# A change to a kernel

A Trainium2 kernel in raw Bass for eight cores. Each change is traced through the code before it is run; then its result is given, and at the end why.

## The inputs

From the reference program:

~~~python
kernel_name = 'mk_seq_postln_d1_jaxref_1024_1702a1'
def setup_inputs(seed: int = 0):
    np.random.seed(seed)
    _w = jnp.asarray
    def _L0_attn_setup():
        import jax, jax.numpy as jnp
        import numpy as np
        NUM_HEADS = 16
        key = jax.random.key(seed)
        ks = jax.random.split(key, 5)
        B, L, D = (2, 2048, 1024)
        x = jax.random.normal(ks[0], (B, L, D), dtype=jnp.float32)
        s = 1.0 / np.sqrt(D)
        Wqkv_w = jax.random.normal(ks[1], (3 * D, D), dtype=jnp.float32) * s
        Wqkv_b = jax.random.normal(ks[2], (3 * D,), dtype=jnp.float32) * 0.01
        out_w = jax.random.normal(ks[3], (D, D), dtype=jnp.float32) * s
        out_b = jax.random.normal(ks[4], (D,), dtype=jnp.float32) * 0.01
        return {'x': x, 'Wqkv_w': Wqkv_w, 'Wqkv_b': Wqkv_b, 'out_w': out_w, 'out_b': out_b}
    _L0_attn_in = _L0_attn_setup()
    def _L0_ffn_setup():
        import jax, jax.numpy as jnp
        import numpy as np
        DIM = 1024
        HIDDEN = 3072
        SCALE = 1.0 / 127.0
        def _dequant(w_int, dtype):
            return w_int.astype(dtype) * jnp.asarray(SCALE, dtype)
        key = jax.random.key(seed)
        k_x, k_g, k_u, k_d = jax.random.split(key, 4)
        x = jax.random.normal(k_x, (4, 2048, DIM), dtype=jnp.float32)
        w_gate = jax.random.randint(k_g, (HIDDEN, DIM), -127, 128, dtype=jnp.int32)
        w_up = jax.random.randint(k_u, (HIDDEN, DIM), -127, 128, dtype=jnp.int32)
        w_down = jax.random.randint(k_d, (DIM, HIDDEN), -127, 128, dtype=jnp.int32)
        return {'x': x, 'w_gate': w_gate, 'w_up': w_up, 'w_down': w_down}
    _L0_ffn_in = _L0_ffn_setup()
    _d = {
        "L0_attn_x": _L0_attn_in["x"],
        "L0_attn_Wqkv_w": _L0_attn_in["Wqkv_w"],
        "L0_attn_Wqkv_b": _L0_attn_in["Wqkv_b"],
        "L0_attn_out_w": _L0_attn_in["out_w"],
        "L0_attn_out_b": _L0_attn_in["out_b"],
        "L0_ffn_w_gate": _L0_ffn_in["w_gate"],
        "L0_ffn_w_up": _L0_ffn_in["w_up"],
        "L0_ffn_w_down": _L0_ffn_in["w_down"],
    }
    _x0 = _d["L0_attn_x"]
    _d["L0_attn_x"] = jax.random.normal(jax.random.fold_in(jax.random.key(seed), 1), (16, 2048, 1024), dtype=_x0.dtype)
    del _x0
    return _d
~~~

## The kernel

This version passes the check below.

~~~python
import contextlib
import numpy as np
import concourse.bass as bass
import concourse.mybir as mybir
from concourse.bass_utils import run_bass_kernel_spmd
F32 = mybir.dt.float32
BF16 = mybir.dt.bfloat16
I32 = mybir.dt.int32
AF = mybir.ActivationFunctionType
ALU = mybir.AluOpType
P = 128
D = 1024
DC = D // P
H3 = 3072
H3C = H3 // P
HEADS = 16
L = 2048
SEQS = 2
CHUNKS = SEQS * L // P
TILES = CHUNKS // 4
SCALE_K = 0.125
SQ = 1.0 / 127.0
EPS = 1e-5
SC, YO, ST, TR = 2, 4, 6, 7
SEMAPHORES = (
    "const", "cols", "bias", "wo", "xf0", "xf1", "xr0", "xr1", "tm0", "tm1", "fm0", "fm1",
    "wqk0", "wqk1", "wqk2", "wqk3", "wqk4", "wqk5", "wqk6", "wqk7", "wv0", "wv1",
    "cv2", "cv3", "cv4", "cv5", "cvd",
    "pair0", "pair1", "pair2", "pair3", "pair4", "pair5",
    "wd0", "wd1", "wd2", "wd3", "wd4", "wd5", "wd6",
    "lf0", "lf1", "lt0", "lt1", "lt2", "lt3", "out0", "out1", "out2",
    "proj", "kev", "qev", "vev", "kscale", "sc", "mask", "y", "yev", "S", "Sev", "kT", "ktev",
    "op", "xob", "res", "sq", "mean", "var", "sqrt", "rstd", "ln", "x1T", "x1ev",
    "g", "u", "silu", "h", "dn",
)
def at_slot(h):
    return 8 * (h // 8) + 4 * (h % 2) + (h % 8) // 2
def s_evacs(G):
    return G - G // 16
def gu_bank(f, hc):
    if f == 0 and hc < 12:
        return 0
    return 4 * (f % 2) + 2 * (hc % 2)
def dn_bank(f, cc):
    side = f % 2 if cc >= 2 else 1 - f % 2
    return 4 * side + 2 * (cc % 2)
WD_LOADS = [(0, 4), (4, 8), (8, 12), (12, 16), (16, 19), (19, 21), (21, 24)]
WD_OF = [i for i, (a, b) in enumerate(WD_LOADS) for _ in range(a, b)]
def build_core_program():
    nc = bass.Bass("TRN2", target_bir_lowering=False, dynamic_dma_scratch_size=8192)
    x_h = nc.dram_tensor("x", [SEQS * L, D], F32, kind="ExternalInput").ap()
    xT_h = nc.dram_tensor("xT", [TILES, P, DC, 512], F32, kind="ExternalInput").ap()
    wqk_h = nc.dram_tensor("wqk", [8, P, DC * 256], F32, kind="ExternalInput").ap()
    wv_h = nc.dram_tensor("wv", [2, P, DC * 512], F32, kind="ExternalInput").ap()
    cols_h = nc.dram_tensor("cols", [P, 16], F32, kind="ExternalInput").ap()
    vb_h = nc.dram_tensor("vb", [1, D], F32, kind="ExternalInput").ap()
    wo_h = nc.dram_tensor("wo", [P, DC * D], F32, kind="ExternalInput").ap()
    ob_h = nc.dram_tensor("ob", [1, D], F32, kind="ExternalInput").ap()
    wgu_h = nc.dram_tensor("wgu", [6, P, 8192], I32, kind="ExternalInput").ap()
    wd_h = nc.dram_tensor("wd", [P, H3C * D], I32, kind="ExternalInput").ap()
    out_h = nc.dram_tensor("out", [SEQS * L, D], F32, kind="ExternalOutput").ap()
    wgu_scr = nc.dram_tensor("wgu_scr", [4, P, 8192], BF16, kind="Internal").ap()
    wd_scr = nc.dram_tensor("wd_scr", [P, H3C * D], BF16, kind="Internal").ap()
    x1t_scr = nc.dram_tensor("x1t_scr", [CHUNKS, P, D], BF16, kind="Internal").ap()
    x1f_scr = nc.dram_tensor("x1f_scr", [CHUNKS, P, D], BF16, kind="Internal").ap()
    probe = nc.alloc_sbuf_tensor("_base_probe", [P, 4], F32)
    top = [nc.lookup_mloc(probe).addr]
    def put(name, shape, dtype, offset):
        return nc.alloc_sbuf_tensor_at(name, shape, dtype, offset=offset)
    def at(name, shape, dtype):
        o = (top[0] + 63) // 64 * 64
        n = 1
        for s in shape[1:]:
            n *= s
        top[0] = o + n * mybir.dt.size(dtype)
        return put(name, shape, dtype, o), o
    wqk, base = at("wqk_bf", [P, 8, DC, 256], BF16)
    wv, _ = at("wv_bf", [P, 2, DC, 512], BF16)
    pairs = [None, None]
    pairs += [put("wgu%d" % j, [P, 2, DC, 512], BF16, base + 16384 * (j - 2)) for j in (2, 3, 4)]
    pairs[0], _ = at("wgu0", [P, 2, DC, 512], BF16)
    pairs[1], _ = at("wgu1", [P, 2, DC, 512], BF16)
    wo, base = at("wo_bf", [P, DC, D], BF16)
    pairs.append(put("wgu5", [P, 2, DC, 512], BF16, base))
    qk0, h_base = at("qk0", [P, 16, 512], BF16)
    v0, _ = at("v0", [P, 4, D], BF16)
    h_fm = put("h_fm", [P, H3C, 512], BF16, h_base)
    v1, wd_base = at("v1", [P, 4, D], BF16)
    qk1, _ = at("qk1", [P, 16, 512], BF16)
    at_sb, _ = at("at_sb", [P, 2, HEADS, P], BF16)
    k_tm, _ = at("k_tm", [P, 2, D], BF16)
    y_fm, _ = at("y_fm", [P, DC, P], BF16)
    x1f, _ = at("x1f", [P, 2, D], BF16)
    S_sb, _ = at("S_sb", [P, 512], BF16)
    vb_bc, _ = at("vb_bc", [P, D], BF16)
    ob_bc, _ = at("ob_bc", [P, D], BF16)
    top[0] = wd_base + H3C * D * 2
    wd = put("wd_bf", [P, H3C, D], BF16, wd_base)
    qk, v = (qk0, qk1), (v0, v1)
    x_fm, base = at("x_fm", [P, 2, DC, 512], BF16)
    x1_fm = put("x1_fm", [P, 2, 4, DC, P], BF16, base)
    h1f, _ = at("h1f", [P, 3, D], F32)
    xr, base = at("xr", [P, 2, D], F32)
    x1_in = put("x1_in", [P, 4, D], BF16, base)
    x1_tm, _ = at("x1_tm", [P, 2, D], BF16)
    silu_s, _ = at("silu_s", [P, 2, 512], BF16)
    sqs, _ = at("sqs", [P, D], BF16)
    ident, _ = at("ident", [P, P], BF16)
    mask, _ = at("mask", [P, P], BF16)
    cols, _ = at("cols_sb", [P, 16], F32)
    ones, _ = at("ones", [1, P], BF16)
    zeros, _ = at("zeros", [1, 512], BF16)
    eps, _ = at("eps", [P, 1], F32)
    stats, _ = at("stats", [P, 3, 8], F32)
    assert top[0] <= 229376, top[0]
    ps = nc.alloc_psum_tensor("ps", [P, 8, 512], F32)
    tr = ps[:, TR, :].bitcast(BF16)
    mask8 = mask[:].unsqueeze(1).to_broadcast([P, 8, P])
    def two(b):
        return ps[:, b:b + 2, :].rearrange("p a n -> p (a n)")
    with contextlib.ExitStack() as ctx:
        sem = {n: ctx.enter_context(nc.semaphore(n)) for n in SEMAPHORES}
        block = ctx.enter_context(nc.Block())
        @block.tensor
        def _(e):
            def projection(T, idx):
                b = idx % 2
                if idx == 0:
                    e.wait_ge(sem["xf%d" % (T % 2)], 16 * (T // 2 + 1))
                if T > 0 and idx < 2:
                    e.wait_ge(sem["vev"], 8 * T - 1 + idx)
                if idx < 16:
                    i = idx // 2
                    oc = i if b else 8 + i
                    if idx >= 2:
                        e.wait_ge(sem["qev" if b else "kev"], 8 * T + i)
                    if T == 0 and i % 2 == 0:
                        e.wait_ge(sem["wqk%d" % (oc // 2)], 16)
                    for kc in range(DC):
                        ins = e.matmul(ps[:, b, :], wqk[:, oc // 2, kc, (oc % 2) * P:(oc % 2 + 1) * P],
                                       x_fm[:, T % 2, kc, :], start=(kc == 0), stop=(kc == DC - 1))
                else:
                    s, n2 = (idx - 16) // 2, idx % 2
                    if idx < 18:
                        e.wait_ge(sem["qev" if b else "kev"], 8 * T + 8)
                        if T == 0:
                            e.wait_ge(sem["wv%d" % n2], 16)
                    else:
                        e.wait_ge(sem["vev"], 8 * T + idx - 17)
                    for kc in range(DC):
                        ins = e.matmul(ps[:, b, :], x_fm[:, T % 2, kc, s * P:(s + 1) * P],
                                       wv[:, n2, kc, :], start=(kc == 0), stop=(kc == DC - 1))
                ins.then_inc(sem["proj"], 1)
            def gate(f, hc):
                n = 24 * f + hc
                b = gu_bank(f, hc)
                if hc == 0:
                    e.wait_ge(sem["lf%d" % (f % 2)], 16 * (f // 2 + 1))
                if f == 0 and hc % 4 == 0:
                    e.wait_ge(sem["pair%d" % (hc // 4)], 16)
                if f == 0 and hc == 0:
                    e.wait_ge(sem["vev"], 8 * TILES - 1)
                elif f == 0 and hc <= 12:
                    e.wait_ge(sem["silu"], hc)
                elif f == 0 and hc == 13:
                    e.wait_ge(sem["mask"], 2 * CHUNKS)
                elif hc < 2:
                    e.wait_ge(sem["res"], CHUNKS + 4 * (f - 1) + hc + 1)
                else:
                    e.wait_ge(sem["silu"], n - 1)
                for kc in range(DC):
                    ins = e.matmul(ps[:, b, :], pairs[hc // 4][:, 0, kc, (hc % 4) * P:(hc % 4 + 1) * P],
                                   x1_fm[:, f % 2, :, kc, :], start=(kc == 0), stop=(kc == DC - 1))
                ins.then_inc(sem["g"], 1)
            def up(f, hc):
                n = 24 * f + hc
                b = gu_bank(f, hc) + 1
                if f == 0 and hc == 0:
                    e.wait_ge(sem["vev"], 8 * TILES)
                elif f == 0 and hc <= 12:
                    e.wait_ge(sem["h"], hc)
                elif hc >= 2 and not (f == 0 and hc == 13):
                    e.wait_ge(sem["h"], n - 1)
                for kc in range(DC):
                    ins = e.matmul(ps[:, b, :], pairs[hc // 4][:, 1, kc, (hc % 4) * P:(hc % 4 + 1) * P],
                                   x1_fm[:, f % 2, :, kc, :], start=(kc == 0), stop=(kc == DC - 1))
                ins.then_inc(sem["u"], 1)
            def fill(G, k):
                T, idx = G // 4, 6 * (G % 4) + k
                if T < TILES - 1:
                    projection(T + 1, idx)
                elif idx % 2 == 0:
                    gate(0, idx // 2)
                else:
                    up(0, idx // 2)
            def scores(G, half):
                T, c = G // 4, G % 4
                if c == 0 and half == 0:
                    e.wait_ge(sem["kev"], 8 * T + 8)
                    e.wait_ge(sem["qev"], 8 * T + 8)
                if 2 * G + half > 0:
                    e.wait_ge(sem["mask"], 2 * G + half)
                for h in range(8 * half, 8 * half + 8):
                    r0, q = 64 * (h % 2), (h % 8) // 2
                    ins = e.matmul(ps[:, SC + h % 2, q * P:(q + 1) * P],
                                   qk[T % 2][r0:r0 + 64, 8 + h // 2, c * P:(c + 1) * P],
                                   qk[T % 2][r0:r0 + 64, h // 2, c * P:(c + 1) * P],
                                   start=(q == 0), stop=(q == 3), skip_group_check=True)
                ins.then_inc(sem["sc"], 1)
            def attend(G):
                T, c, g = G // 4, G % 4, G % 16
                e.wait_ge(sem["mask"], 2 * G + 2)
                e.wait_ge(sem["vev"], 8 * T + 2 * c + 2)
                if G > 0:
                    e.wait_ge(sem["res"], G)
                for h in range(HEADS):
                    r0, pair = 64 * (h % 2), h // 2
                    ins = e.matmul(ps[r0:r0 + 64, YO + pair // 4, (pair % 4) * P:(pair % 4 + 1) * P],
                                   v[T % 2][:, c, h * 64:(h + 1) * 64], at_sb[:, G % 2, at_slot(h), :],
                                   start=(pair % 4 == 0), stop=(g == 0), skip_group_check=True)
                if g > 0:
                    e.wait_ge(sem["Sev"], s_evacs(G))
                    for h in range(HEADS):
                        r0, pair = 64 * (h % 2), h // 2
                        ins = e.matmul(ps[r0:r0 + 64, YO + pair // 4, (pair % 4) * P:(pair % 4 + 1) * P],
                                       S_sb[r0:r0 + 64, pair * 64:(pair + 1) * 64],
                                       qk[T % 2][r0:r0 + 64, pair, c * P:(c + 1) * P],
                                       start=False, stop=True, skip_group_check=True)
                ins.then_inc(sem["y"], 1)
            def update_state(G):
                T, c, g = G // 4, G % 4, G % 16
                if g == 15:
                    return
                e.wait_ge(sem["ktev"], G + 1)
                if g == 0:
                    if G > 0:
                        e.wait_ge(sem["Sev"], s_evacs(G - 1))
                    e.matmul(ps[:, ST, :], ones[0:1, :], zeros[0:1, :], start=True, stop=True,
                             skip_group_check=True)
                for h in range(HEADS):
                    r0, pair = 64 * (h % 2), h // 2
                    ins = e.matmul(ps[r0:r0 + 64, ST, pair * 64:(pair + 1) * 64],
                                   k_tm[:, G % 2, h * 64:(h + 1) * 64], v[T % 2][:, c, h * 64:(h + 1) * 64],
                                   start=False, stop=(g == 14), skip_group_check=True)
                ins.then_inc(sem["S"], 1)
            def out_projection(G):
                e.wait_ge(sem["yev"], G + 1)
                if G == 0:
                    e.wait_ge(sem["wo"], 16)
                for n2 in range(2):
                    for kc in range(DC):
                        ins = e.matmul(ps[:, YO + n2, :], y_fm[:, kc, :], wo[:, kc, n2 * 512:(n2 + 1) * 512],
                                       start=(kc == 0), stop=(kc == DC - 1))
                ins.then_inc(sem["op"], 1)
            def k_transposes(G):
                T, c = G // 4, G % 4
                if c == 0:
                    e.wait_ge(sem["kev"], 8 * T + 8)
                if G > 2:
                    e.wait_ge(sem["x1ev"], G - 2)
                for fc in range(DC):
                    ins = e.transpose(tr[:, fc * P:(fc + 1) * P], qk[T % 2][:, 8 + fc, c * P:(c + 1) * P], ident[:])
                ins.then_inc(sem["kT"], 1)
            def x1_transposes(G):
                e.wait_ge(sem["ln"], G + 1)
                e.wait_ge(sem["ktev"], min(G + 3, CHUNKS))
                if G > 0:
                    e.wait_ge(sem["x1ev"], G)
                for fc in range(DC):
                    ins = e.transpose(tr[:, fc * P:(fc + 1) * P], x1_tm[:, G % 2, fc * P:(fc + 1) * P], ident[:])
                ins.then_inc(sem["x1T"], 1)
            def down(f, cc):
                b = dn_bank(f, cc)
                n = CHUNKS + 4 * f + cc
                if cc >= 2:
                    e.wait_ge(sem["h"], 24 * f + 21 + cc)
                elif f > 0:
                    e.wait_ge(sem["res"], n - 1)
                elif cc == 0:
                    e.wait_ge(sem["res"], CHUNKS)
                else:
                    e.wait_ge(sem["x1ev"], CHUNKS)
                    e.wait_ge(sem["Sev"], s_evacs(CHUNKS - 1))
                for hc in range(H3C):
                    if cc == 0:
                        e.wait_ge(sem["h"], 24 * f + hc + 1)
                        if f == 0:
                            e.wait_ge(sem["wd%d" % WD_OF[hc]], 16)
                    for n2 in range(2):
                        ins = e.matmul(ps[:, b + n2, :], h_fm[:, hc, cc * P:(cc + 1) * P],
                                       wd[:, hc, n2 * 512:(n2 + 1) * 512],
                                       start=(hc == 0), stop=(hc == H3C - 1))
                ins.then_inc(sem["dn"], 1)
            e.wait_ge(sem["const"], 7)
            for idx in range(24):
                projection(0, idx)
                if idx == 18:
                    scores(0, 0)
                if idx == 20:
                    scores(0, 1)
                if idx == 22:
                    k_transposes(0)
            for G in range(CHUNKS):
                more = G + 1 < CHUNKS
                if more:
                    scores(G + 1, 0)
                fill(G, 0)
                attend(G)
                update_state(G)
                fill(G, 1)
                if more:
                    scores(G + 1, 1)
                fill(G, 2)
                out_projection(G)
                if more:
                    k_transposes(G + 1)
                fill(G, 3)
                if G > 0:
                    x1_transposes(G - 1)
                fill(G, 4)
                fill(G, 5)
            for hc in range(12, H3C):
                gate(0, hc)
                up(0, hc)
                if hc == 13:
                    x1_transposes(CHUNKS - 1)
            for f in range(TILES):
                for hc in range(H3C if f else 0):
                    gate(f, hc)
                    up(f, hc)
                for cc in range(4):
                    down(f, cc)
        @block.vector
        def _(e):
            def q_evacuation(T, i):
                e.wait_ge(sem["proj"], 24 * T + 2 * i + 2)
                e.tensor_scalar(qk[T % 2][:, i, :], ps[:, 1, :], 1.0, cols[:, i:i + 1],
                                ALU.mult, ALU.add).then_inc(sem["qev"], 1)
            def v_evacuation(T, j):
                e.wait_ge(sem["proj"], 24 * T + 16 + j + 1)
                s, n2 = j // 2, j % 2
                e.tensor_tensor(v[T % 2][:, s, n2 * 512:(n2 + 1) * 512], ps[:, n2, :],
                                vb_bc[:, n2 * 512:(n2 + 1) * 512], ALU.add).then_inc(sem["vev"], 1)
            def hidden(f, hc):
                n = 24 * f + hc
                e.wait_ge(sem["silu"], n + 1)
                e.wait_ge(sem["u"], n + 1)
                e.tensor_tensor(h_fm[:, hc, :], silu_s[:, n % 2, :], ps[:, gu_bank(f, hc) + 1, :],
                                ALU.mult).then_inc(sem["h"], 1)
            def fill(G, k):
                T, idx = G // 4, 6 * (G % 4) + k
                if T == TILES - 1:
                    if idx % 2:
                        hidden(0, idx // 2)
                elif idx >= 16:
                    v_evacuation(T + 1, idx - 16)
                elif idx % 2:
                    q_evacuation(T + 1, idx // 2)
            def causal(G, half):
                e.wait_ge(sem["sc"], 2 * G + half + 1)
                e.tensor_tensor(at_sb[:, G % 2, 8 * half:8 * half + 8, :],
                                ps[:, SC:SC + 2, :].rearrange("p a (b q) -> p (a b) q", q=P),
                                mask8, ALU.mult).then_inc(sem["mask"], 1)
            def residual(G):
                e.wait_ge(sem["op"], G + 1)
                e.wait_ge(sem["xob"], G + 1)
                if G > 2:
                    e.wait_ge(sem["ln"], G - 2)
                e.scalar_tensor_tensor(h1f[:, G % 3, :], two(YO), 1.0, xr[:, G % 2, :], ALU.mult, ALU.add,
                                       accum_out=stats[:, G % 3, 0:1]).then_inc(sem["res"], 1)
            def residual2(f, cc):
                n = CHUNKS + 4 * f + cc
                q = 4 * f + cc
                e.wait_ge(sem["dn"], q + 1)
                e.wait_ge(sem["lt%d" % cc], 16 * (f + 1))
                if q > 2:
                    e.wait_ge(sem["out%d" % (n % 3)], 16 * (q // 3))
                else:
                    e.wait_ge(sem["ln"], n - 2)
                e.scalar_tensor_tensor(h1f[:, n % 3, :], two(dn_bank(f, cc)), SQ * SQ, x1_in[:, cc, :],
                                       ALU.mult, ALU.add,
                                       accum_out=stats[:, n % 3, 0:1]).then_inc(sem["res"], 1)
            def moments(n):
                st = stats[:, n % 3, :]
                e.wait_ge(sem["res"], n + 1)
                e.tensor_scalar_mul(st[:, 2:3], st[:, 0:1], -1.0 / (D * D)).then_inc(sem["mean"], 1)
                e.tensor_scalar_mul(st[:, 3:4], st[:, 0:1], -1.0 / D).then_inc(sem["mean"], 1)
                e.wait_ge(sem["mean"], 2 * n + 2)
                e.wait_ge(sem["sq"], n + 1)
                e.scalar_tensor_tensor(st[:, 4:5], st[:, 0:1], st[:, 2:3], st[:, 1:2],
                                       ALU.mult, ALU.add).then_inc(sem["var"], 1)
            def reciprocal(n):
                e.wait_ge(sem["sqrt"], n + 1)
                e.reciprocal(stats[:, n % 3, 6:7], stats[:, n % 3, 5:6]).then_inc(sem["rstd"], 1)
            def x1_evacuation(G):
                e.wait_ge(sem["x1T"], G + 1)
                if G > 1:
                    e.wait_ge(sem["fm%d" % (G % 2)], 16 * (G // 2))
                e.tensor_copy(x1f[:, G % 2, :], tr).then_inc(sem["x1ev"], 1)
            e.wait_ge(sem["cols"], 16)
            e.tensor_scalar_mul(cols[:, 8:16], cols[:, 8:16], SCALE_K).then_inc(sem["kscale"], 1)
            e.wait_ge(sem["bias"], 32)
            e.wait_ge(sem["const"], 7)
            for idx in range(24):
                if idx >= 16:
                    v_evacuation(0, idx - 16)
                elif idx % 2:
                    q_evacuation(0, idx // 2)
                if idx == 18:
                    causal(0, 0)
                if idx == 20:
                    causal(0, 1)
            for G in range(CHUNKS):
                more = G + 1 < CHUNKS
                if more:
                    causal(G + 1, 0)
                fill(G, 0)
                fill(G, 1)
                if more:
                    causal(G + 1, 1)
                fill(G, 2)
                residual(G)
                fill(G, 3)
                moments(G)
                if G > 0:
                    x1_evacuation(G - 1)
                reciprocal(G)
                fill(G, 4)
                fill(G, 5)
            for f in range(TILES):
                for hc in range(0 if f else 12, H3C):
                    hidden(f, hc)
                    if f == 0 and hc == 13:
                        x1_evacuation(CHUNKS - 1)
                    if f > 0 and hc == 1:
                        reciprocal(CHUNKS + 4 * f - 1)
                for cc in range(4):
                    residual2(f, cc)
                    moments(CHUNKS + 4 * f + cc)
                    if cc < 3 or f == TILES - 1:
                        reciprocal(CHUNKS + 4 * f + cc)
        @block.scalar
        def _(e):
            def k_evacuation(T, i):
                e.wait_ge(sem["proj"], 24 * T + 2 * i + 1)
                e.activation(qk[T % 2][:, 8 + i, :], ps[:, 0, :], AF.Identity, bias=cols[:, 8 + i:9 + i],
                             scale=SCALE_K).then_inc(sem["kev"], 1)
            def silu(f, hc):
                n = 24 * f + hc
                e.wait_ge(sem["g"], n + 1)
                if n > 1:
                    e.wait_ge(sem["h"], n - 1)
                e.activation(silu_s[:, n % 2, :], ps[:, gu_bank(f, hc), :], AF.Silu,
                             scale=SQ).then_inc(sem["silu"], 1)
            def fill(G, k):
                T, idx = G // 4, 6 * (G % 4) + k
                if idx % 2 == 0:
                    if T == TILES - 1:
                        silu(0, idx // 2)
                    elif idx < 16:
                        k_evacuation(T + 1, idx // 2)
            def square(n):
                e.wait_ge(sem["res"], n + 1)
                e.activation(sqs[:], h1f[:, n % 3, :], AF.Square, scale=1.0 / 32.0,
                             accum_out=stats[:, n % 3, 1:2]).then_inc(sem["sq"], 1)
            def root(n):
                e.wait_ge(sem["var"], n + 1)
                e.activation(stats[:, n % 3, 5:6], stats[:, n % 3, 4:5], AF.Sqrt,
                             bias=eps[:]).then_inc(sem["sqrt"], 1)
            def k_tokens(G):
                e.wait_ge(sem["kT"], G + 1)
                e.activation(k_tm[:, G % 2, :], tr, AF.Copy).then_inc(sem["ktev"], 1)
            e.wait_ge(sem["kscale"], 1)
            e.wait_ge(sem["const"], 7)
            for idx in range(0, 16, 2):
                k_evacuation(0, idx // 2)
            k_tokens(0)
            for G in range(CHUNKS):
                fill(G, 0)
                e.wait_ge(sem["y"], G + 1)
                e.activation(y_fm[:].rearrange("p a n -> p (a n)"), two(YO), AF.Copy).then_inc(sem["yev"], 1)
                if (G + 1) % 16 > 0:
                    e.wait_ge(sem["S"], s_evacs(G + 1))
                    e.activation(S_sb[:], ps[:, ST, :], AF.Copy).then_inc(sem["Sev"], 1)
                fill(G, 2)
                if G + 1 < CHUNKS:
                    k_tokens(G + 1)
                square(G)
                root(G)
                fill(G, 4)
            for f in range(TILES):
                for hc in range(0 if f else 12, H3C):
                    silu(f, hc)
                    if f > 0 and hc == 1:
                        root(CHUNKS + 4 * f - 1)
                for cc in range(4):
                    square(CHUNKS + 4 * f + cc)
                    if cc < 3 or f == TILES - 1:
                        root(CHUNKS + 4 * f + cc)
        @block.gpsimd
        def _(e):
            def load_x_fm(T):
                if T > 1:
                    e.wait_ge(sem["proj"], 24 * (T - 1))
                e.dma_start(out=x_fm[:, T % 2, :, :], in_=xT_h[T],
                            max_dma_last_dim=8192).then_inc(sem["xf%d" % (T % 2)], 16)
            def convert(k):
                if k < 16:
                    c = slice((k % 4) * 2048, (k % 4 + 1) * 2048)
                    e.dma_start(out=wgu_scr[k // 4][:, c], in_=wgu_h[2 + k // 4][:, c],
                                max_dma_last_dim=8192).then_inc(sem["cv%d" % (2 + k // 4)], 16)
                elif k < 28:
                    c = slice((k - 16) * 2048, (k - 15) * 2048)
                    e.dma_start(out=wd_scr[:, c], in_=wd_h[:, c],
                                max_dma_last_dim=8192).then_inc(sem["cvd"], 16)
            def add_bias(G):
                e.wait_ge(sem["xr%d" % (G % 2)], 16 * (G // 2 + 1))
                e.tensor_tensor(xr[:, G % 2, :], xr[:, G % 2, :], ob_bc[:], ALU.add).then_inc(sem["xob"], 1)
            def normalise(n, dest):
                st = stats[:, n % 3, :]
                e.wait_ge(sem["rstd"], n + 1)
                e.tensor_scalar(dest, h1f[:, n % 3, :], st[:, 3:4], st[:, 6:7],
                                ALU.add, ALU.mult).then_inc(sem["ln"], 1)
            load_x_fm(0)
            for i in range(4):
                e.dma_start(out=wqk[:, 4 + i, :, :], in_=wqk_h[4 + i],
                            max_dma_last_dim=8192).then_inc(sem["wqk%d" % (4 + i)], 16)
                e.dma_start(out=wqk[:, i, :, :], in_=wqk_h[i],
                            max_dma_last_dim=8192).then_inc(sem["wqk%d" % i], 16)
            e.dma_start(out=vb_bc[:], in_=vb_h.partition_broadcast(P)).then_inc(sem["bias"], 16)
            e.dma_start(out=ob_bc[:], in_=ob_h.partition_broadcast(P)).then_inc(sem["bias"], 16)
            for n2 in range(2):
                e.dma_start(out=wv[:, n2, :, :], in_=wv_h[n2],
                            max_dma_last_dim=8192).then_inc(sem["wv%d" % n2], 16)
            e.memset(ident[:], 0.0).then_inc(sem["const"], 1)
            e.wait_ge(sem["const"], 1)
            e.affine_select(out=ident[:], in_=ident[:], compare_op=ALU.not_equal, fill=1.0, base=0,
                            pattern=[[-1, P]], channel_multiplier=1).then_inc(sem["const"], 1)
            e.memset(mask[:], 1.0).then_inc(sem["const"], 1)
            e.wait_ge(sem["const"], 3)
            e.affine_select(out=mask[:], in_=mask[:], compare_op=ALU.is_ge, fill=0.0, base=0,
                            pattern=[[1, P]], channel_multiplier=-1).then_inc(sem["const"], 1)
            e.memset(ones[:], 1.0).then_inc(sem["const"], 1)
            e.memset(zeros[:], 0.0).then_inc(sem["const"], 1)
            e.memset(eps[:], EPS).then_inc(sem["const"], 1)
            e.dma_start(out=wo[:], in_=wo_h, max_dma_last_dim=8192).then_inc(sem["wo"], 16)
            load_x_fm(1)
            e.wait_ge(sem["bias"], 32)
            add_bias(0)
            for G in range(CHUNKS):
                T = G // 4
                if G + 1 < CHUNKS:
                    add_bias(G + 1)
                if G % 4 == 0 and T + 2 < TILES:
                    load_x_fm(T + 2)
                if G in (1, 2):
                    e.dma_start(out=pairs[G - 1][:].rearrange("p a b c -> p (a b c)"), in_=wgu_h[G - 1],
                                max_dma_last_dim=8192).then_inc(sem["pair%d" % (G - 1)], 16)
                if G >= 3:
                    convert(2 * (G - 3))
                    convert(2 * (G - 3) + 1)
                if G > 1:
                    e.wait_ge(sem["tm%d" % (G % 2)], 16 * (G // 2))
                    e.wait_ge(sem["x1T"], G - 1)
                normalise(G, x1_tm[:, G % 2, :])
            for n in range(CHUNKS, 2 * CHUNKS):
                normalise(n, h1f[:, n % 3, :])
        @block.sync
        def _(e):
            def load_xr(G):
                if G > 1:
                    e.wait_ge(sem["res"], G - 1)
                e.dma_start(out=xr[:, G % 2, :], in_=x_h[G * P:(G + 1) * P, :]).then_inc(sem["xr%d" % (G % 2)], 16)
            def store_x1(G):
                e.wait_ge(sem["ln"], G + 1)
                e.dma_start(out=x1t_scr[G], in_=x1_tm[:, G % 2, :]).then_inc(sem["tm%d" % (G % 2)], 16)
            def store_x1f(G):
                e.wait_ge(sem["x1ev"], G + 1)
                e.dma_start(out=x1f_scr[G], in_=x1f[:, G % 2, :]).then_inc(sem["fm%d" % (G % 2)], 16)
            def load_x1f(f):
                e.wait_ge(sem["fm0"], 16 * (2 * f + 2))
                e.wait_ge(sem["fm1"], 16 * (2 * f + 2))
                if f < 2:
                    e.wait_ge(sem["proj"], 24 * (TILES - 1 + f))
                else:
                    e.wait_ge(sem["u"], 24 * (f - 1))
                e.dma_start(out=x1_fm[:, f % 2, :, :, :].rearrange("p s k t -> p s (k t)"),
                            in_=x1f_scr[4 * f:4 * f + 4].rearrange("s p n -> p s n"),
                            ).then_inc(sem["lf%d" % (f % 2)], 16)
            def load_x1(f, cc):
                n = CHUNKS + 4 * f + cc
                e.wait_ge(sem["tm%d" % (cc % 2)], 16 * (2 * f + cc // 2 + 1))
                if f > 0:
                    e.wait_ge(sem["res"], n - 3)
                e.dma_start(out=x1_in[:, cc, :], in_=x1t_scr[4 * f + cc]).then_inc(sem["lt%d" % cc], 16)
            def load_pair(j):
                e.wait_ge(sem["cv%d" % j], 64)
                e.dma_start(out=pairs[j][:].rearrange("p a b c -> p (a b c)"),
                            in_=wgu_scr[j - 2]).then_inc(sem["pair%d" % j], 16)
            def load_wd(i):
                a, b = WD_LOADS[i]
                e.dma_start(out=wd[:, a:b, :].rearrange("p a n -> p (a n)"),
                            in_=wd_scr[:, a * D:b * D]).then_inc(sem["wd%d" % i], 16)
            def store_out(q):
                n = CHUNKS + q
                e.wait_ge(sem["ln"], n + 1)
                e.dma_start(out=out_h[q * P:(q + 1) * P, :], in_=h1f[:, n % 3, :]).then_inc(sem["out%d" % (n % 3)], 16)
            e.dma_start(out=cols[:], in_=cols_h).then_inc(sem["cols"], 16)
            load_xr(0)
            load_xr(1)
            for G in range(CHUNKS):
                if G == CHUNKS - 6:
                    load_x1f(0)
                if G == CHUNKS - 4:
                    e.wait_ge(sem["proj"], 24 * TILES)
                    load_pair(2)
                    load_pair(3)
                    load_pair(4)
                    load_x1f(1)
                if G + 2 < CHUNKS:
                    load_xr(G + 2)
                store_x1(G)
                if G > 0:
                    store_x1f(G - 1)
            e.wait_ge(sem["op"], CHUNKS)
            e.wait_ge(sem["xob"], CHUNKS)
            load_pair(5)
            e.wait_ge(sem["cvd"], 16 * 12)
            for i in (6, 0, 1, 2, 3, 4):
                load_wd(i)
            e.wait_ge(sem["res"], CHUNKS)
            for cc in range(4):
                load_x1(0, cc)
            store_x1f(CHUNKS - 1)
            e.wait_ge(sem["fm0"], 16 * CHUNKS // 2)
            e.wait_ge(sem["fm1"], 16 * CHUNKS // 2)
            load_wd(5)
            for f in range(TILES):
                if f > 0 and f + 1 < TILES:
                    load_x1f(f + 1)
                for cc in range(4):
                    if f + 1 < TILES:
                        load_x1(f + 1, cc)
                    store_out(4 * f + cc)
            e.wait_ge(sem["out0"], 16 * 11)
            e.wait_ge(sem["out1"], 16 * 10)
            e.wait_ge(sem["out2"], 16 * 11)
    return nc
_NC_CACHE = {}
def kernel(L0_attn_x, L0_attn_Wqkv_w, L0_attn_Wqkv_b, L0_attn_out_w,
           L0_attn_out_b, L0_ffn_w_gate, L0_ffn_w_up, L0_ffn_w_down):
    x = np.ascontiguousarray(np.asarray(L0_attn_x, dtype=np.float32))
    wqkv = np.asarray(L0_attn_Wqkv_w, np.float32)
    bias = np.asarray(L0_attn_Wqkv_b, np.float32)
    wqk = np.ascontiguousarray(wqkv[:2 * D].reshape(8, 256, DC, P).transpose(0, 3, 2, 1)).reshape(8, P, DC * 256)
    wv = np.ascontiguousarray(wqkv[2 * D:].reshape(2, 512, DC, P).transpose(0, 3, 2, 1)).reshape(2, P, DC * 512)
    cols = np.ascontiguousarray(bias[:2 * D].reshape(16, P).T)
    vb = np.ascontiguousarray(bias[2 * D:].reshape(1, D))
    wo = np.ascontiguousarray(np.asarray(L0_attn_out_w, np.float32).reshape(D, DC, P)
                              .transpose(2, 1, 0)).reshape(P, DC * D)
    ob = np.ascontiguousarray(np.asarray(L0_attn_out_b, np.float32).reshape(1, D))
    gu = np.stack([np.asarray(L0_ffn_w_gate, np.int32), np.asarray(L0_ffn_w_up, np.int32)])
    wgu = np.ascontiguousarray(gu.reshape(2, 6, 512, DC, P).transpose(1, 4, 0, 3, 2)).reshape(6, P, 8192)
    wd = np.ascontiguousarray(np.asarray(L0_ffn_w_down, np.int32).reshape(D, H3C, P)
                              .transpose(2, 1, 0)).reshape(P, H3C * D)
    if "nc" not in _NC_CACHE:
        _NC_CACHE["nc"] = build_core_program()
    nc = _NC_CACHE["nc"]
    in_maps = []
    for core in range(8):
        xc = x[2 * core:2 * core + 2].reshape(SEQS * L, D)
        xT = np.ascontiguousarray(xc.reshape(TILES, 512, DC, P).transpose(0, 3, 2, 1))
        in_maps.append({
            "x": np.ascontiguousarray(xc), "xT": xT, "wqk": wqk, "wv": wv, "cols": cols, "vb": vb,
            "wo": wo, "ob": ob, "wgu": wgu, "wd": wd,
        })
    res = run_bass_kernel_spmd(nc, in_maps, core_ids=list(range(8)))
    return np.concatenate([r["out"].reshape(SEQS, L, D) for r in res.results], axis=0)
~~~

## The check

Each version is built for the chip and then run in the instruction-level simulator with its race detector on. The run must end, and the outputs must be finite and agree with the reference within bounds. A version can fail by a data race, a semaphore race, a deadlock, NaN or inf, wrong values, a read of memory that it has not written, or a refusal by the build. The simulator fills memory that was never written with NaN and refuses most reads of bytes that still belong to an earlier tile. The race detector takes semaphore waits and drains, with what follows from them, as order. Queue order serves between TensorE's matmuls and transposes, except in the row-tile case below; on another engine it does not order a compute instruction's write after an earlier compute instruction's read, whatever the distance. It also counts as data races, when nothing orders them, two engines on one PSUM bank and 32-partition quadrant, reads included; two matmuls from different row tiles of one tiling mode into one bank and quadrant; and two Pool instructions in which different Q7 cores both read or both write the same 16 partitions, the cores being counted from each operand's start partition. A wait on an engine's compute instruction covers its earlier compute instructions. Most reads of SBUF or PSUM bytes last written under another tensor's name are refused, padding included.

## Change 1, to the kernel above

~~~diff
--- before.py
+++ after.py
@@ -23,13 +23,13 @@
 EPS = 1e-5
 SC, YO, ST, TR = 2, 4, 6, 7
 SEMAPHORES = (
-    "const", "cols", "bias", "wo", "xf0", "xf1", "xr0", "xr1", "tm0", "tm1", "fm0", "fm1",
+    "const", "cols", "bias", "wo", "xf0", "xf1", "xr0", "xr1", "kt0", "kt1", "tm0", "tm1", "fm0", "fm1",
     "wqk0", "wqk1", "wqk2", "wqk3", "wqk4", "wqk5", "wqk6", "wqk7", "wv0", "wv1",
     "cv2", "cv3", "cv4", "cv5", "cvd",
     "pair0", "pair1", "pair2", "pair3", "pair4", "pair5",
     "wd0", "wd1", "wd2", "wd3", "wd4", "wd5", "wd6",
     "lf0", "lf1", "lt0", "lt1", "lt2", "lt3", "out0", "out1", "out2",
-    "proj", "kev", "qev", "vev", "kscale", "sc", "mask", "y", "yev", "S", "Sev", "kT", "ktev",
+    "proj", "kev", "qev", "vev", "kscale", "sc", "mask", "y", "yev", "S", "Sev",
     "op", "xob", "res", "sq", "mean", "var", "sqrt", "rstd", "ln", "x1T", "x1ev",
     "g", "u", "silu", "h", "dn",
 )
@@ -37,6 +37,8 @@
     return 8 * (h // 8) + 4 * (h % 2) + (h % 8) // 2
 def s_evacs(G):
     return G - G // 16
+def k_loads(G):
+    return G // 2 + 1 - (G % 2) * ((G + 1) // 16)
 def gu_bank(f, hc):
     if f == 0 and hc < 12:
         return 0
@@ -82,11 +84,13 @@
     pairs[1], _ = at("wgu1", [P, 2, DC, 512], BF16)
     wo, base = at("wo_bf", [P, DC, D], BF16)
     pairs.append(put("wgu5", [P, 2, DC, 512], BF16, base))
-    qk0, h_base = at("qk0", [P, 16, 512], BF16)
+    q0, h_base = at("q0", [P, DC, 512], BF16)
+    k0, _ = at("k0", [P, 4, DC, P], BF16)
     v0, _ = at("v0", [P, 4, D], BF16)
     h_fm = put("h_fm", [P, H3C, 512], BF16, h_base)
     v1, wd_base = at("v1", [P, 4, D], BF16)
-    qk1, _ = at("qk1", [P, 16, 512], BF16)
+    q1, _ = at("q1", [P, DC, 512], BF16)
+    k1, _ = at("k1", [P, 4, DC, P], BF16)
     at_sb, _ = at("at_sb", [P, 2, HEADS, P], BF16)
     k_tm, _ = at("k_tm", [P, 2, D], BF16)
     y_fm, _ = at("y_fm", [P, DC, P], BF16)
@@ -96,7 +100,7 @@
     ob_bc, _ = at("ob_bc", [P, D], BF16)
     top[0] = wd_base + H3C * D * 2
     wd = put("wd_bf", [P, H3C, D], BF16, wd_base)
-    qk, v = (qk0, qk1), (v0, v1)
+    q_fm, k_fm, v = (q0, q1), (k0, k1), (v0, v1)
     x_fm, base = at("x_fm", [P, 2, DC, 512], BF16)
     x1_fm = put("x1_fm", [P, 2, 4, DC, P], BF16, base)
     h1f, _ = at("h1f", [P, 3, D], F32)
@@ -203,8 +207,8 @@
                 for h in range(8 * half, 8 * half + 8):
                     r0, q = 64 * (h % 2), (h % 8) // 2
                     ins = e.matmul(ps[:, SC + h % 2, q * P:(q + 1) * P],
-                                   qk[T % 2][r0:r0 + 64, 8 + h // 2, c * P:(c + 1) * P],
-                                   qk[T % 2][r0:r0 + 64, h // 2, c * P:(c + 1) * P],
+                                   k_fm[T % 2][r0:r0 + 64, c, h // 2, :],
+                                   q_fm[T % 2][r0:r0 + 64, h // 2, c * P:(c + 1) * P],
                                    start=(q == 0), stop=(q == 3), skip_group_check=True)
                 ins.then_inc(sem["sc"], 1)
             def attend(G):
@@ -224,14 +228,14 @@
                         r0, pair = 64 * (h % 2), h // 2
                         ins = e.matmul(ps[r0:r0 + 64, YO + pair // 4, (pair % 4) * P:(pair % 4 + 1) * P],
                                        S_sb[r0:r0 + 64, pair * 64:(pair + 1) * 64],
-                                       qk[T % 2][r0:r0 + 64, pair, c * P:(c + 1) * P],
+                                       q_fm[T % 2][r0:r0 + 64, pair, c * P:(c + 1) * P],
                                        start=False, stop=True, skip_group_check=True)
                 ins.then_inc(sem["y"], 1)
             def update_state(G):
                 T, c, g = G // 4, G % 4, G % 16
                 if g == 15:
                     return
-                e.wait_ge(sem["ktev"], G + 1)
+                e.wait_ge(sem["kt%d" % (G % 2)], 16 * k_loads(G))
                 if g == 0:
                     if G > 0:
                         e.wait_ge(sem["Sev"], s_evacs(G - 1))
@@ -252,18 +256,8 @@
                         ins = e.matmul(ps[:, YO + n2, :], y_fm[:, kc, :], wo[:, kc, n2 * 512:(n2 + 1) * 512],
                                        start=(kc == 0), stop=(kc == DC - 1))
                 ins.then_inc(sem["op"], 1)
-            def k_transposes(G):
-                T, c = G // 4, G % 4
-                if c == 0:
-                    e.wait_ge(sem["kev"], 8 * T + 8)
-                if G > 2:
-                    e.wait_ge(sem["x1ev"], G - 2)
-                for fc in range(DC):
-                    ins = e.transpose(tr[:, fc * P:(fc + 1) * P], qk[T % 2][:, 8 + fc, c * P:(c + 1) * P], ident[:])
-                ins.then_inc(sem["kT"], 1)
             def x1_transposes(G):
                 e.wait_ge(sem["ln"], G + 1)
-                e.wait_ge(sem["ktev"], min(G + 3, CHUNKS))
                 if G > 0:
                     e.wait_ge(sem["x1ev"], G)
                 for fc in range(DC):
@@ -298,8 +292,6 @@
                     scores(0, 0)
                 if idx == 20:
                     scores(0, 1)
-                if idx == 22:
-                    k_transposes(0)
             for G in range(CHUNKS):
                 more = G + 1 < CHUNKS
                 if more:
@@ -312,8 +304,6 @@
                     scores(G + 1, 1)
                 fill(G, 2)
                 out_projection(G)
-                if more:
-                    k_transposes(G + 1)
                 fill(G, 3)
                 if G > 0:
                     x1_transposes(G - 1)
@@ -334,7 +324,7 @@
         def _(e):
             def q_evacuation(T, i):
                 e.wait_ge(sem["proj"], 24 * T + 2 * i + 2)
-                e.tensor_scalar(qk[T % 2][:, i, :], ps[:, 1, :], 1.0, cols[:, i:i + 1],
+                e.tensor_scalar(q_fm[T % 2][:, i, :], ps[:, 1, :], 1.0, cols[:, i:i + 1],
                                 ALU.mult, ALU.add).then_inc(sem["qev"], 1)
             def v_evacuation(T, j):
                 e.wait_ge(sem["proj"], 24 * T + 16 + j + 1)
@@ -443,8 +433,11 @@
         def _(e):
             def k_evacuation(T, i):
                 e.wait_ge(sem["proj"], 24 * T + 2 * i + 1)
-                e.activation(qk[T % 2][:, 8 + i, :], ps[:, 0, :], AF.Identity, bias=cols[:, 8 + i:9 + i],
-                             scale=SCALE_K).then_inc(sem["kev"], 1)
+                if T > 1 and i == 0:
+                    e.wait_ge(sem["kt0"], 16 * k_loads(4 * T - 6))
+                    e.wait_ge(sem["kt1"], 16 * k_loads(4 * T - 5))
+                e.activation(k_fm[T % 2][:, :, i, :], ps[:, 0, :].rearrange("p (c t) -> p c t", t=P), AF.Identity,
+                             bias=cols[:, 8 + i:9 + i], scale=SCALE_K).then_inc(sem["kev"], 1)
             def silu(f, hc):
                 n = 24 * f + hc
                 e.wait_ge(sem["g"], n + 1)
@@ -467,14 +460,10 @@
                 e.wait_ge(sem["var"], n + 1)
                 e.activation(stats[:, n % 3, 5:6], stats[:, n % 3, 4:5], AF.Sqrt,
                              bias=eps[:]).then_inc(sem["sqrt"], 1)
-            def k_tokens(G):
-                e.wait_ge(sem["kT"], G + 1)
-                e.activation(k_tm[:, G % 2, :], tr, AF.Copy).then_inc(sem["ktev"], 1)
             e.wait_ge(sem["kscale"], 1)
             e.wait_ge(sem["const"], 7)
             for idx in range(0, 16, 2):
                 k_evacuation(0, idx // 2)
-            k_tokens(0)
             for G in range(CHUNKS):
                 fill(G, 0)
                 e.wait_ge(sem["y"], G + 1)
@@ -483,8 +472,6 @@
                     e.wait_ge(sem["S"], s_evacs(G + 1))
                     e.activation(S_sb[:], ps[:, ST, :], AF.Copy).then_inc(sem["Sev"], 1)
                 fill(G, 2)
-                if G + 1 < CHUNKS:
-                    k_tokens(G + 1)
                 square(G)
                 root(G)
                 fill(G, 4)
@@ -577,6 +564,15 @@
             def store_x1f(G):
                 e.wait_ge(sem["x1ev"], G + 1)
                 e.dma_start(out=x1f_scr[G], in_=x1f[:, G % 2, :]).then_inc(sem["fm%d" % (G % 2)], 16)
+            def k_tokens(G):
+                T, c = G // 4, G % 4
+                if c == 0:
+                    e.wait_ge(sem["kev"], 8 * T + 8)
+                if G > 1:
+                    e.wait_ge(sem["S"], s_evacs(G - 1))
+                e.dma_start_transpose(k_tm[:, G % 2, :].rearrange("p (a n) -> p a n", n=P),
+                                      k_fm[T % 2][:, c, :, :].rearrange("p a n -> p (a n)"),
+                                      ).then_inc(sem["kt%d" % (G % 2)], 16)
             def load_x1f(f):
                 e.wait_ge(sem["fm0"], 16 * (2 * f + 2))
                 e.wait_ge(sem["fm1"], 16 * (2 * f + 2))
@@ -608,7 +604,10 @@
             e.dma_start(out=cols[:], in_=cols_h).then_inc(sem["cols"], 16)
             load_xr(0)
             load_xr(1)
+            k_tokens(0)
             for G in range(CHUNKS):
+                if G + 1 < CHUNKS and (G + 1) % 16 < 15:
+                    k_tokens(G + 1)
                 if G == CHUNKS - 6:
                     load_x1f(0)
                 if G == CHUNKS - 4:
@@ -624,6 +623,8 @@
                     store_x1f(G - 1)
             e.wait_ge(sem["op"], CHUNKS)
             e.wait_ge(sem["xob"], CHUNKS)
+            e.wait_ge(sem["kt0"], 16 * k_loads(CHUNKS - 2))
+            e.wait_ge(sem["kt1"], 16 * k_loads(CHUNKS - 1))
             load_pair(5)
             e.wait_ge(sem["cvd"], 16 * 12)
             for i in (6, 0, 1, 2, 3, 4):
~~~

### Trace

1. Diff, in order.
 - Semaphores: `kt0`, `kt1` are added; `kT`, `ktev` are dropped.
 - `k_loads(G)` is added as a count helper.
 - `qk0`/`qk1` `[P,16,512]` split into `q0`,`k0`,`q1`,`k1`, with K stored as `[P,4,DC,P]`.
 - `scores` and `attend` read the new names. `update_state` waits on `kt%d`.
 - `k_transposes` (PE, bank 7) and its calls are removed. `x1_transposes` loses its `ktev` wait.
 - `q_evacuation` writes `q_fm`. `k_evacuation` writes a permuted `k_fm` and waits on `kt0`/`kt1`.
 - ACT `k_tokens` is removed. SP gains `k_tokens` using `dma_start_transpose` into `k_tm`.
 - SP waits for `kt0`/`kt1` before `load_pair(5)`.

2. Layout. `q0` is 8·512·2 = 8192 B and `k0` is 4·8·128·2 = 8192 B, together the old 16384 B. `h_fm` is 24576 B and still covers exactly q0, k0 and v0. `wd_bf` is 49152 B over v1 8192, q1 8192, k1 8192, at_sb 8192, k_tm 4096, y_fm 2048, x1f 4096, S_sb 1024, vb 2048, ob 2048: also 49152. No address moves.

3. Content of K. The evacuation reads PSUM as `p (c t)` and writes `k_fm[T % 2][:, :, i, :]`, so k_fm[p,c,i,t] is feature 128i+p, token 128c+t. `scores` takes `[r0:r0+64, c, h // 2, :]`: head h occupies rows 64(h%2) of feature block h//2, as before. The ACT operand is [128,4,128] on both sides, with partitions from dim 0 and a bf16 SBUF output; legal.

4. Does the DMA transpose give token-major K? The input is `[128, 1024]` with free order (a, t). The output view is `[128, 8, 128]`. Transposing each 128-column block a gives out[t,a,p] = in[p,128a+t], which is k_tm[t,128a+p], the features `update_state` slices as `h * 64`. The Trainium skill's DMA page asks for an HWDGE queue, a 2-byte dtype, an SBUF destination, a partition count that is a multiple of 16 and 32-byte alignment. SP, bf16, SBUF, 128 and `at`'s 64-byte rounding meet these; slot 1 starts 2048 B on, and chunk c at 2048c. It lists SBUF→SBUF transposes but does not state the builder's rank rule for the output, so a small uncertainty stays.

5. Two transposes in flight: can they corrupt each other? `k_tokens(G)` and `k_tokens(G+1)` may overlap, but both are issued from SP. The Trainium skill's DMA page counts the transposes from SP as one stream; the hazard is between streams. No other line transposes by DMA.

6. Counts. k_loads: G=0→1, 1→1, 2→2, 13→7, 14→8, 15→8−1=7, 16→9, 17→9−1=8, 30→16, 31→16−2=14. Chunks 15 and 31 are never loaded: the loop skips `(G + 1) % 16 == 15`. Odd loads through 17 are 1,3,…,13,17 = 8. The numbers match.

7. Can later increments of one `kt` semaphore satisfy a wait early? `k_tokens(G)` waits `S >= s_evacs(G-1)`. For G=2 that is 1, the update of chunk 0, which itself waited kt0>=16. For G=16, s_evacs(15)=15 covers update 14, which waited kt0>=128. For G=17, s_evacs(16)=15 covers update 13. For G=18, s_evacs(17)=16 covers update 16. So the previous load on a slot has fully landed before the next is issued, and its PE reader is finished. This closes the k_tm write-after-read and the shared-semaphore question.

8. K ready for the DMA? At c==0 SP waits `kev >= 8T+8`; later chunks of the tile follow on SP after that wait. Chunk 0 waits kev>=8.

9. K overwritten while being transposed? `k_evacuation(T,0)` for T>1 waits k_loads(4T−6) and k_loads(4T−5), the chunks c=2 and c=3 of tile T−2. For T=2: G=2→32 and G=3→32. Chunks c=0 and 1 precede on the same semaphores. For T=5, 4T−5=15 gives 7, chunk 13, the last odd load of that tile. The scores reads of tile T−2 precede projection(T) on PE, and `proj` covers them.

10. `h_fm` over k0: hidden(0,8) writes k0's bytes at G=30. It waits `u >= 9`, incremented after update 26 and 27 on PE, which waited kt0 and kt1. Reads of q0 and v0 are covered the same way. For `wd_bf` over k1 and k_tm, SP waits kt0>=256 and kt1>=224, plus `op >= CHUNKS`, before `load_wd`. Those cover the DMA reads, the DMA writes and the PE reads.

11. Waits lost with the removed blocks. Before `down(0, 1)`, bank 7 now has only x1 transposes and the DVE copy: `x1_transposes(G)` waits x1ev>=G and the copy waits x1T>=G+1. The ACT copy from `tr` is gone, so its conflict is gone. `scores` still waits kev at each tile start. `square(G)` and `root(G)` retain their own waits `res` and `var`. `S_sb` is rewritten after S, which follows attend on PE. `ident` is still used by x1.

12. Could SP's blocking order deadlock? At loop G, `k_tokens(G+1)` needs update G−1. Before it, loop G−1 needed res>=G, ln>=G and x1ev>=G−1, all from bodies up to G−1. PE needs kt(G+1) only in body G+1. In loop 3, k_tokens(4) needs kev>=16, produced by ACT in G=0..2. ACT's wait at G=4T−4 needs chunk 4T−5, issued at loop 4T−6. At loop 28, `proj >= 192` comes from fill(27,5), and k_tokens(29) is already issued; k_tokens(30) follows at loop 29, with conversions cv2–cv4 issued by G=8. After the loop, kt1>=224 is met by chunk 29. No cycle appears.

13. Weighing. The riskiest new access is the SP transpose reading `k_fm` and writing `k_tm`; it is closed by `kev`, the `S >= s_evacs(G-1)` wait, and the `kt` waits in update_state and k_evacuation. The remaining doubt is the builder's or simulator's acceptance of the 3-D transpose output. The forecast is a pass.

Verdict before the run: it passes the check (chance of passing: 80 in 100).

### Result

The version passed the check. It also gave the right result on a Trainium2 chip.

## Why change 1 passed

A near version failed with a data race:

~~~text
RaceCondition: Single-core race (core 0)
WRITE(wd_bf_66) without proper synchronization with prior op READ(k1_58) that updates kt1 to 256, but this WRITE only waited on kt1 >= 240. Both are SDMA packets (numbered per (queue, engine) ring, over the whole run, in the order their producers registered them): prior is packets on HWDGE queue of SP (qSPDynamicHW) engines 0,1,2,3,4,5,6,7,8,9,10,11,12,13,14,15 (#128 on engine 0); current is packets on HWDGE queue of SP (qSPDynamicHW) engines 0,1,2,3,4,5,6,7,8,9,10,11,12,13,14,15 (#137 on engine 0): the two DMAs spray these bytes over their engines differently (or the simulator does not know w [cut]
[cut]
~~~

From that version to this one:

~~~diff
--- before.py
+++ after.py
@@ -38,4 +38,6 @@
 def s_evacs(G):
     return G - G // 16
+def k_loads(G):
+    return G // 2 + 1 - (G % 2) * ((G + 1) // 16)
 def gu_bank(f, hc):
     if f == 0 and hc < 12:
@@ -234,5 +236,5 @@
                 if g == 15:
                     return
-                e.wait_ge(sem["kt%d" % (G % 2)], 16 * (G // 2 + 1))
+                e.wait_ge(sem["kt%d" % (G % 2)], 16 * k_loads(G))
                 if g == 0:
                     if G > 0:
@@ -433,6 +435,6 @@
                 e.wait_ge(sem["proj"], 24 * T + 2 * i + 1)
                 if T > 1 and i == 0:
-                    e.wait_ge(sem["kt0"], 16 * (2 * T - 2))
-                    e.wait_ge(sem["kt1"], 16 * (2 * T - 2))
+                    e.wait_ge(sem["kt0"], 16 * k_loads(4 * T - 6))
+                    e.wait_ge(sem["kt1"], 16 * k_loads(4 * T - 5))
                 e.activation(k_fm[T % 2][:, :, i, :], ps[:, 0, :].rearrange("p (c t) -> p c t", t=P), AF.Identity,
                              bias=cols[:, 8 + i:9 + i], scale=SCALE_K).then_inc(sem["kev"], 1)
@@ -605,5 +607,5 @@
             k_tokens(0)
             for G in range(CHUNKS):
-                if G + 1 < CHUNKS:
+                if G + 1 < CHUNKS and (G + 1) % 16 < 15:
                     k_tokens(G + 1)
                 if G == CHUNKS - 6:
@@ -622,4 +624,6 @@
             e.wait_ge(sem["op"], CHUNKS)
             e.wait_ge(sem["xob"], CHUNKS)
+            e.wait_ge(sem["kt0"], 16 * k_loads(CHUNKS - 2))
+            e.wait_ge(sem["kt1"], 16 * k_loads(CHUNKS - 1))
             load_pair(5)
             e.wait_ge(sem["cvd"], 16 * 12)
~~~

The easiest place to break is the reuse of `k1` by `wd_bf`. Counting from the start of `wd_bf`, `k1` holds bytes 16384 to 24575, and `load_wd(2)` writes hidden blocks 8 to 11 there.

Chunks 15 and 31 have no state update, because `update_state` returns at `g == 15`. A transpose of either would have no PE reader and no PE wait of its own. The near version, guarded only by `if G + 1 < CHUNKS:`, issued chunk 31 as the sixteenth odd load, taking `kt1` to 256. The last PE wait on `kt1` was at chunk 29, 16·(29//2+1) = 240. SP inherited 240 through `op >= CHUNKS`, and the message names exactly that gap: READ of k1 at 256, WRITE of wd_bf waiting for 240.

Here `(G + 1) % 16 < 15` drops both unread transposes, and `k_loads` recounts the rest: 16 even, 14 odd. `k_loads(29)` gives 224, the final `kt1` value, so the wait covers every odd chunk's read of `k1`; the even chunks' reads count on `kt0`. The added waits before `load_pair(5)` state 256 and 224 directly; PE's waits at chunks 30 and 29 already carry them.

The rule, from the message and the Trainium skill's DMA page: one queue does not order two DMAs that spray the shared bytes over their engines differently; the full completion count does.

The trace in hindsight. The forecast was right. Step 6, which found that chunks 15 and 31 are never loaded, together with step 10's final counts 256 and 224, decided it.

Step 2 is false in one sum: "also 49152". The listed sizes add to 48128 B; `wd_bf` takes 49152 B and runs 1024 B past the end of `ob_bc`, the last of them. `top[0] = wd_base + H3C * D * 2` reserves that space, so no address moves and the conclusion stands.

The result settles the doubt of steps 4 and 13: the build accepts the three-dimensional transpose output, and the values are right in the simulator and on the chip.

To carry over. When PE transposes become DMA transposes whose source or destination memory is later reused, check that every issued transfer, including one whose result nobody reads, is covered by a full-count wait before its source is overwritten.
